# A change to a kernel

A Trainium2 kernel in raw Bass. Each change is traced through the code before it is run; then its result is given, and at the end why.

## The inputs

The reference program's inputs, by name, type and shape:

~~~text
x: float32 [32, 32, 512]
ctx_768: float32 [32, 257, 384]
mask_BxS_bk0: bool [32, 32]
L0_xattn_Wq: float32 [512, 512]
L0_xattn_Wkv: float32 [1024, 384]
L0_attn_Wq: float32 [512, 1024]
L0_attn_bq: float32 [1024]
L0_attn_Wk: float32 [512, 1024]
L0_attn_bk: float32 [1024]
L0_attn_Wv: float32 [512, 1024]
L0_attn_bv: float32 [1024]
L0_attn_Wb: float32 [512, 16]
L0_attn_bb: float32 [16]
L0_attn_Wfd: float32 [512, 16]
L0_attn_bfd: float32 [16]
L0_attn_fast_decay_bias: float32 [16]
L0_attn_Wsd: float32 [512, 16]
L0_attn_bsd: float32 [16]
L0_attn_slow_decay_bias: float32 [16]
L0_attn_Wfg: float32 [512, 16]
L0_attn_bfg: float32 [16]
L0_attn_Wsg: float32 [512, 16]
L0_attn_bsg: float32 [16]
L0_attn_Wg: float32 [512, 1024]
L0_attn_bg: float32 [1024]
L0_attn_onorm_w: float32 [64]
L0_attn_Wo: float32 [1024, 512]
L0_attn_bo: float32 [512]
L0_attn_resonance_flux: float32 []
L0_ffn_router_w: float32 [512, 8]
L0_ffn_gate_proj: float32 [8, 512, 1408]
L0_ffn_up_proj: float32 [8, 512, 1408]
L0_ffn_down_proj: float32 [8, 1408, 512]
~~~

## The kernel

This version passes the check below. Parts that the changes do not touch are left out, as marked.

~~~python
from contextlib import ExitStack
import concourse.bass as bass
from concourse import mybir
F32 = mybir.dt.float32
F32R = mybir.dt.float32r
U8 = mybir.dt.uint8
ALU = mybir.AluOpType
ACT = mybir.ActivationFunctionType
AX = mybir.AxisListType
P = 128
B, N, C = 32, 32, 512
TOK = B * N
NT = TOK // P
# ... lines 14 to 21 left out
HALF = TOK // 2
TH = HALF // P
# ... lines 24 to 26 left out
E, F = 8, 1408
FC = F // P
NG = 5
EPS = 1e-5
class Chain:
    def __init__(self, eng, sem):
        self.eng, self.sem, self.n, self.base = eng, sem, 0, 0
    def link(self, ins):
        self.n += 1
        ins.then_inc(self.sem, 1)
        self.eng.wait_ge(self.sem, self.base + self.n)
def layer_norm(nc, tag, x_nat, xnT, ident, psum, row_scale=None, residual_T=None, before=None, after=None):
    with ExitStack() as ctx:
        sb = lambda name, shape: ctx.enter_context(nc.sbuf_tensor(tag + name, shape, F32))
        sem = lambda name: ctx.enter_context(nc.semaphore(tag + name))
        stats, mv = sb("stats", [P, NT, 6]), sb("mv", [P, NT, 2])
        var, std, rs = sb("var", [P, NT]), sb("std", [P, NT]), sb("rs", [P, NT])
        xn = sb("xn", [P, NT, C])
# ... lines 45 to 47 left out
        with nc.Block() as block:
# ... lines 49 to 57 left out
            def _(dve):
# ... lines 59 to 61 left out
                for t in range(NT):
                    if residual_T is not None:
                        dve.wait_ge(res_ready, t + 1)
                        nc.vector.tensor_tensor(x_nat[:, t, :], x_nat[:, t, :], psum[2 + t % 2], ALU.add).then_inc(added, 1)
                        dve.wait_ge(added, t + 1)
                    ins = nc.vector.bn_stats(stats[:, t, :], x_nat[:, t, :])
                ch.link(ins)
                for t in range(NT):
                    ins = nc.vector.bn_aggr(mv[:, t, :], stats[:, t, :])
                ch.link(ins)
                nc.vector.tensor_scalar(var[:, :], mv[:, :, 1], EPS, None, ALU.add).then_inc(var_ready, 1)
# ... lines 73 to 76 left out
                for t in range(NT):
                    nc.vector.tensor_scalar(xn[:, t, :], x_nat[:, t, :], mv[:, t, 0:1], rs[:, t:t + 1],
                                            ALU.subtract, ALU.mult).then_inc(xn_ready, 1)
            @block.scalar
            def _(act):
                act.wait_ge(var_ready, 1)
                nc.scalar.activation(std[:, :], var[:, :], ACT.Sqrt).then_inc(std_ready, 1)
                for t in range(NT):
                    act.wait_ge(tr_done, t + 1)
                    nc.scalar.copy(xnT[:, :, t * P:(t + 1) * P],
                                   psum[t % 2].rearrange("p (k n) -> p k n", k=KC)).then_inc(copied, 1)
            @block.tensor
            def _(pe):
                if "tensor" in b:
                    b["tensor"](pe)
                if residual_T is not None:
                    for t in range(NT):
# ... lines 94 to 99 left out
                for t in range(NT):
# ... lines 101 to 106 left out
                if after is not None:
                    pe.wait_ge(copied, NT)
                    after(pe)
def cross_attention(nc, d, ps, ident, x_nat, xnT, mask_scale):
    with ExitStack() as ctx:
        sb = lambda name, shape: ctx.enter_context(nc.sbuf_tensor(name, shape, F32))
        sem = lambda name: ctx.enter_context(nc.semaphore(name))
# ... lines 114 to 120 left out
        mask_u8 = ctx.enter_context(nc.sbuf_tensor("mask_u8", [P, NT], U8))
        x_in, w_in, consts, vl_done, vl_copied, vl_out = (sem("x_in"), sem("xw_in"), sem("consts"), sem("vl_done"),
                                                          sem("vl_copied"), sem("vl_out"))
        def load(sp):
            sp.dma_start(x_nat[:, :, :], d["x"].rearrange("(t p) c -> p t c", p=P)).then_inc(x_in, 16)
# ... lines 126 to 132 left out
        def constants(pool):
# ... lines 134 to 136 left out
            nc.gpsimd.affine_select(out=ident[:, :], in_=ident[:, :], compare_op=ALU.not_equal, fill=1.0, base=0,
# ... lines 138 to 154 left out
        layer_norm(nc, "n1_", x_nat, xnT, ident, ps, row_scale=mask_scale[:, :],
# ... lines 156 to 175 left out
        layer_norm(nc, "n2_", x_nat, xnT, ident, ps, residual_T=oT)
def attend(nc, d, ps, ident, wkv, block_mask, qT, oT, vl_out):
    with ExitStack() as ctx:
        sb = lambda name, shape: ctx.enter_context(nc.sbuf_tensor(name, shape, F32))
        sem = lambda name: ctx.enter_context(nc.semaphore(name))
# ... lines 181 to 196 left out
        def batches(eng, step):
            step(0, 0, 0)
            with eng.Fori(0, B // 2 - 1) as i:
# ... lines 200 to 202 left out
        first = lambda b: isinstance(b, int) and b == 0
        with nc.Block() as block:
            @block.sync
            def _(sp):
                def step(b, s):
                    sp.dma_start(ctxT[s][:, :, :], d["ctxT"][bass.ds(b, 1), :, :].rearrange("a (k p) m -> p (a k) m", p=P)
                                 ).then_inc(ctx_in[s], 16)
                    sp.dma_start(v_tail[s][:, :], d["v_last"][bass.ds(b, 1), :]).then_inc(ctx_in[s], 16)
# ... lines 211 to 218 left out
            def _(pe):
                def keys_values(b, s, r):
# ... lines 221 to 228 left out
                    if not (isinstance(b, int) and b < 2):
# ... lines 230 to 241 left out
                def apply(b, s, values_ahead):
# ... lines 243 to 255 left out
                    for c in range(KC):
                        cols = slice(c * P, (c + 1) * P)
                        for m in range(2):
                            pe.matmul(ps[7][:, cols], val[s][:, m, cols], probT[s][:, m, cols], start=(m == 0), stop=False)
                        mm = pe.matmul(ps[7][:, cols], v_tail[s][:, cols], probT_tail[s][:, cols], start=False, stop=True)
# ... lines 261 to 266 left out
                with pe.Fori(0, B // 2 - 1) as i:
# ... lines 268 to 275 left out
            def _(act):
                def step(b, s, r):
                    for c in range(KC):
                        act.wait_ge(k_done, b * KC + c + 1)
                        nc.scalar.copy(kT[s][:, c, :], ps[c][:, 0:M]).then_inc(k_copied, 1)
                    if not (isinstance(b, int) and b < 2):
                        act.wait_ge(o_done, b - 1)
                    for m in range(2):
                        act.wait_ge(v_done, b * 2 + m + 1)
                        nc.scalar.copy(val[s][:, m, :], ps[4 + m]).then_inc(v_copied, 1)
# ... lines 286 to 291 left out
            def _(dve):
                def spread_queries(b, s):
                    if not (isinstance(b, int) and b < 2):
                        dve.wait_ge(s_done, (b - 1) * KC)
                    q = qT[:, :, bass.ds(b * N, N)]
# ... lines 297 to 309 left out
                def take(b, s):
# ... lines 311 to 319 left out
                    nc.vector.tensor_reduce(oT[:, :, bass.ds(b * N, N)], o_masked[:, :, :, :].rearrange("p c h n -> p c n h"),
                                            AX.X, ALU.add).then_inc(o_taken, 1)
# ... lines 322 to 326 left out
                with dve.Fori(0, B // 2 - 1) as i:
# ... lines 328 to 334 left out
def project(nc, d, ps, ident, xnT, v_nat):
    with ExitStack() as ctx:
        sb = lambda name, shape: ctx.enter_context(nc.sbuf_tensor(name, shape, F32))
        sem = lambda name: ctx.enter_context(nc.semaphore(name))
# ... lines 339 to 358 left out
        with nc.Block() as block:
            @block.sync
            def _(sp):
# ... lines 362 to 373 left out
                for t in range(NT):
# ... lines 375 to 383 left out
                for s in range(2):
                    sp.wait_ge(gram_out[s], 16 * NT // 2)
# ... lines 386 to 393 left out
            def tile_cols(t):
                return slice((t % TH) * P, (t % TH + 1) * P)
            @block.tensor
            def _(pe):
                for hf in range(2):
                    cols = slice(hf * HALF, (hf + 1) * HALF)
                    n = hf * JOBS
                    for part in (0, 1, 3, 2):
                        if hf == 0:
                            pe.wait_ge(w_in[part], [64, 16, 16, 16 * (2 * NG + 2)][part])
                        for c in range(HC if part < 3 else 1):
                            if n >= 3:
                                pe.wait_ge(pj_used, n - 2)
                            for k in range(KC):
                                if part < 3:
                                    mm = pe.matmul(ps[PJ_BANK[n % 3]], w[part][:, k, c * P:(c + 1) * P], xnT[:, k, cols],
                                                   start=(k == 0), stop=(k == KC - 1))
                                else:
                                    mm = pe.matmul(ps[PJ_BANK[n % 3]][0:NG * H, :], w_gates[:, k, :], xnT[:, k, cols],
# ... lines 413 to 423 left out
                    for t in range(hf * TH, (hf + 1) * TH):
# ... lines 425 to 447 left out
            def take_pair(eng, copy, a, t, j):
# ... lines 449 to 454 left out
                if j == 6:
                    copy(v_nat[:, t, a * 512:(a + 1) * 512], bank).then_inc(used, 1)
                    return
                for b in range(BT):
# ... lines 459 to 465 left out
                    ins = copy(dst, src)
                ins.then_inc(used, 1)
            @block.vector
            def _(dve):
                dve.wait_ge(w_in[3], 16 * (2 * NG + 2))
                nc.vector.tensor_tensor(g_bias[:, :], g_bias[:, :], g_bias2[:, :], ALU.add).then_inc(bias_done, 1)
                for hf in range(2):
# ... lines 473 to 479 left out
                    for t in range(hf * TH, (hf + 1) * TH):
# ... lines 481 to 483 left out
            def _(act):
                for hf in range(2):
                    cols = slice(hf * HALF, (hf + 1) * HALF)
                    if hf:
                        act.wait_ge(pair_done, hf * TH * PAIRS)
                    n = hf * JOBS
                    for part in (0, 1, 3, 2):
                        for c in range(HC if part < 3 else 1):
                            act.wait_ge(pj_done, n + 1)
                            if part == 3:
                                act.wait_ge(bias_done, 1)
                                nc.scalar.activation(gates[:, cols], ps[PJ_BANK[n % 3]][0:NG * H, :], ACT.Sigmoid,
# ... lines 496 to 501 left out
                    for t in range(hf * TH, (hf + 1) * TH):
                        for j in range(PAIRS):
                            take_pair(act, nc.scalar.copy, 1, t, j)
def recurrence(nc, d, hf):
    with ExitStack() as ctx:
        sb = lambda name, shape: ctx.enter_context(nc.sbuf_tensor(f"{name}_{hf}", shape, F32))
        sem = lambda name: ctx.enter_context(nc.semaphore(f"{name}_{hf}"))
# ... lines 509 to 540 left out
        with nc.Block() as block:
# ... lines 542 to 560 left out
            def _(pool):
# ... lines 562 to 569 left out
                for t in range(N):
# ... lines 571 to 578 left out
                    nc.gpsimd.tensor_tensor(outsum[:, :, 0:m], outs[:, :, 0, 0:m], outs[:, :, 1, 0:m], ALU.add).then_inc(out_done, 1)
# ... lines 580 to 591 left out
            def _(dve):
# ... lines 593 to 599 left out
                ts(rkq[:, :, 0, :], diag(0), 1e-6, None, ALU.add)
                ts(rkq[:, :, 1, :], gt[:, :, NG, :], 1e-6, None, ALU.add).then_inc(sq_ready, 1)
                rf1 = rf[:, 0:1]
                ts(mix[:, 0, 2:3], rf1, 0.0, 1.0, ALU.mult, ALU.add)
                ts(mix[:, 2, 4:5], rf1, 0.0, 1.0, ALU.mult, ALU.add)
# ... lines 605 to 610 left out
                link(ts(mix[:, 1, 3:4], rf1, rf1, 1.0, ALU.mult, ALU.add))
                nc.vector.tensor_copy(mix[:, :, 5:8], mix[:, :, 2:5])
                red(mix[:, :, 8:9], mix[:, :, 2:5], AX.X, ALU.add)
                nc.vector.scalar_tensor_tensor(mix[:, :, 0], mix[:, :, 2], 2.0, mix[:, :, 3], ALU.mult, ALU.add)
                link(nc.vector.scalar_tensor_tensor(mix[:, :, 1], mix[:, :, 4], 2.0, mix[:, :, 3], ALU.mult, ALU.add))
# ... lines 616 to 629 left out
                for i in range(2, 5):
                    for s in range(SG):
                        nc.vector.scalar_tensor_tensor(cf[:, s, :, i], beta[:, s, :], -2.0, kap[:, s, :], ALU.mult, ALU.add)
# ... lines 633 to 640 left out
                for t in range(N):
                    m = 2 * t
                    if t:
# ... lines 644 to 649 left out
                        link(red(pred[:, :, 0:t], prod[:, :, 0:t, 0:m], AX.X, ALU.add))
# ... lines 651 to 656 left out
                        link(red(vp[:, :, 0:t + 1], prod[:, :, 0:t + 1, 0:t], AX.X, ALU.add))
# ... lines 658 to 660 left out
                    if t:
# ... lines 662 to 665 left out
                        link(red(z[:, :, 2:5], dots[:, :, :, 0:t], AX.X, ALU.add))
                    link(tt(zz[:, :, :, :], wz[:, :, t, :, :], bc(z[:, :, None, :], [SG, 3, 9]), ALU.mult))
                    link(red(n2[:, :, :], zz[:, :, :, :], AX.X, ALU.add))
# ... lines 669 to 673 left out
                    nc.vector.scalar_tensor_tensor(psi[u][:, :, 0, 0:w], phi[:, :, 1, 0:w], rf1, phi[:, :, 0, 0:w], ALU.mult, ALU.add)
                    nc.vector.scalar_tensor_tensor(psi[u][:, :, 1, 0:w], phi[:, :, 0, 0:w], rf1, phi[:, :, 1, 0:w], ALU.mult, ALU.add)
# ... lines 676 to 685 left out
def outputs(nc, d, ps, x_nat, xnT, v_nat):
    with ExitStack() as ctx:
        sb = lambda name, shape: ctx.enter_context(nc.sbuf_tensor(name, shape, F32))
        sem = lambda name: ctx.enter_context(nc.semaphore(name))
# ... lines 690 to 700 left out
        ss_done, rms_done, inv_done, normed, y_done, y_used = (sem("ss_done"), sem("rms_done"), sem("oinv_done"), sem("normed"),
                                                               sem("y_done"), sem("y_used"))
        x_bias = sem("x_bias")
        with nc.Block() as block:
            @block.sync
            def _(sp):
# ... lines 707 to 712 left out
                for t in range(NT):
# ... lines 714 to 732 left out
            def _(pe):
# ... lines 734 to 744 left out
                for t in range(NT):
                    s = t % 2
                    pe.wait_ge(t_in[s], 16 * 3 * BT * (t // 2 + 1))
                    if t:
                        pe.wait_ge(y_used, t)
# ... lines 750 to 777 left out
            def _(act):
# ... lines 779 to 784 left out
                for t in range(NT):
                    act.wait_ge(u_done, t + 1)
                    for i in range(BT):
                        nc.scalar.copy(u[:, i, :], ps[i]).then_inc(u_copied, 1)
# ... lines 789 to 803 left out
            def _(dve):
                dve.wait_ge(w_in, 96)
                dve.wait_ge(g_used, 2 * HC)
                for t in range(NT):
                    nc.vector.tensor_tensor(x_nat[:, t, :], x_nat[:, t, :], bo[:, :], ALU.add).then_inc(x_bias, 1)
# ... lines 809 to 818 left out
                    dve.wait_ge(rms_done, 2 * (t + 1))
                    nc.vector.reciprocal(o_rms[:, :, :], o_rms[:, :, :]).then_inc(inv_done, 1)
                    dve.wait_ge(inv_done, t + 1)
                    dve.wait_ge(o_gated, 4 * (t + 1))
                    nc.vector.scalar_tensor_tensor(o_g[:, :, :], o_rms[:, :, :], w_norm[:, 0:1], o_g[:, :, :],
                                                   ALU.mult, ALU.mult).then_inc(normed, 1)
                    dve.wait_ge(y_done, t + 1)
                    dve.wait_ge(x_bias, t + 1)
                    nc.vector.tensor_tensor(x_nat[:, t, :], x_nat[:, t, :], ps[2], ALU.add).then_inc(y_used, 1)
def delta_rule(nc, d, ps, ident, x_nat, xnT):
    with nc.sbuf_tensor("v_nat", [P, NT, H * DK], F32) as v_nat:
        project(nc, d, ps, ident, xnT, v_nat)
        for hf in range(2):
            recurrence(nc, d, hf)
        outputs(nc, d, ps, x_nat, xnT, v_nat)
    layer_norm(nc, "n3_", x_nat, xnT, ident, ps)
SCRATCH = {"v_last": (B, C), "gram": (TOK, H * 3 * N), "gates": ((NG + 1) * H, TOK),
           "coef": (B * H, N * 2 * N), "outw": (B * H, 2 * N * N)}
def route(nc, d, ps, xnT, weight):
    with ExitStack() as ctx:
        sb = lambda name, shape: ctx.enter_context(nc.sbuf_tensor(name, shape, F32))
        sem = lambda name: ctx.enter_context(nc.semaphore(name))
        router = sb("router", [P, KC, E])
        order = sb("order", [P, E])
        s, best, at_best, first = sb("s", [P, NT, E]), sb("best", [P, NT]), sb("at_best", [P, NT, E]), sb("first", [P, NT])
        top, chosen, left, e = sb("top", [P, NT, E]), sb("chosen", [P, NT, E]), sb("left", [P, NT, E]), sb("expd", [P, NT, E])
        total = sb("r_total", [P, NT])
        w_in, consts, scored, own, shifted, exp_done = sem("rt_in"), sem("rt_consts"), sem("scored"), sem("rt_own"), sem("shifted"), sem("rt_exp")
        wide = lambda ap: ap[:, :, None].to_broadcast([P, NT, E])
        with nc.Block() as block:
            @block.sync
            def _(sp):
                sp.dma_start(router[:, :, :], d["router_w"].rearrange("(k p) e -> p k e", p=P)).then_inc(w_in, 16)
            @block.gpsimd
            def _(pool):
                for x in range(E):
                    nc.gpsimd.memset(order[:, x:x + 1], float(E - x)).then_inc(consts, 1)
            @block.tensor
            def _(pe):
                pe.wait_ge(w_in, 16)
                for t in range(NT):
                    for k in range(KC):
                        mm = pe.matmul(ps[0][:, t * E:(t + 1) * E], xnT[:, k, t * P:(t + 1) * P], router[:, k, :],
                                       start=(k == 0), stop=(k == KC - 1))
                mm.then_inc(scored, 1)
            @block.scalar
            def _(act):
                act.wait_ge(shifted, 1)
                nc.scalar.activation(e[:, :, :], e[:, :, :], ACT.Exp).then_inc(exp_done, 1)
            @block.vector
            def _(dve):
                link = Chain(dve, own).link
                tt, red = nc.vector.tensor_tensor, nc.vector.tensor_reduce
                dve.wait_ge(scored, 1)
                dve.wait_ge(consts, E)
                link(nc.vector.tensor_copy(s[:, :, :], ps[0][:, 0:NT * E].rearrange("p (t e) -> p t e", e=E)))
                link(nc.vector.tensor_copy(left[:, :, :], s[:, :, :]))
                for rank in range(2):
                    link(red(best[:, :], left[:, :, :], AX.X, ALU.max))
                    if rank == 0:
                        tt(e[:, :, :], s[:, :, :], wide(best), ALU.subtract).then_inc(shifted, 1)
                    link(tt(at_best[:, :, :], left[:, :, :], wide(best), ALU.is_equal))
                    link(tt(at_best[:, :, :], at_best[:, :, :], order[:, None, :].to_broadcast([P, NT, E]), ALU.mult))
                    link(red(first[:, :], at_best[:, :, :], AX.X, ALU.max))
                    link(tt(top[:, :, :], at_best[:, :, :], wide(first), ALU.is_equal))
                    if rank == 0:
                        link(nc.vector.tensor_copy(chosen[:, :, :], top[:, :, :]))
                        link(nc.vector.scalar_tensor_tensor(left[:, :, :], top[:, :, :], -3e38, left[:, :, :], ALU.mult, ALU.add))
                    else:
                        link(tt(chosen[:, :, :], chosen[:, :, :], top[:, :, :], ALU.add))
                dve.wait_ge(exp_done, 1)
                link(tt(e[:, :, :], e[:, :, :], chosen[:, :, :], ALU.mult))
                link(red(total[:, :], e[:, :, :], AX.X, ALU.add))
                link(nc.vector.reciprocal(total[:, :], total[:, :]))
                link(tt(weight[:, :, :], e[:, :, :], wide(total), ALU.mult))
def experts(nc, d, ps, ident, x_nat, xnT, out):
    with ExitStack() as ctx:
        sb = lambda name, shape, dt=F32: ctx.enter_context(nc.sbuf_tensor(name, shape, dt))
        sem = lambda name: ctx.enter_context(nc.semaphore(name))
        weight = sb("weight", [P, NT, E])
# ... lines 899 to 906 stand in the diff
        h_lo = [sb(f"h_lo{s}", [P, HALF], F32R) for s in range(2)]
        raw_in = [sem(f"raw_in{s}") for s in range(2)]
        xh_done, xl_done, wh_done, wl_done = sem("xh_done"), sem("xl_done"), sem("wh_done"), sem("wl_done")
        gate_done, up_done, silu_done, hid_done, hh_done, hl_done, down_done, y_used, stored = (
            sem("gate_done"), sem("up_done"), sem("silu_done"), sem("hid_done"), sem("hh_done"), sem("hl_done"),
            sem("down_done"), sem("ey_used"), sem("stored"))
        STEPS = 2 * FC
        with nc.Block() as block:
            @block.sync
            def _(sp):
                for g in range(E * STEPS):
                    e, f, s = g // STEPS, g % FC, g % 2
                    if g >= 2:
                        sp.wait_ge(wl_done, g - 1)
                        sp.wait_ge(wh_done, g - 1)
                    cols = slice(f * P, (f + 1) * P)
                    for n, src in enumerate(("gate_proj", "up_proj")):
                        sp.dma_start(raw[s][:, n, :].rearrange("p (k f) -> p k f", k=KC),
                                     d[src][e][:, cols].rearrange("(k p) f -> p k f", p=P)).then_inc(raw_in[s], 16)
                    sp.dma_start(raw[s][:, 2, :], d["down_proj"][e][cols, :]).then_inc(raw_in[s], 16)
                sp.wait_ge(y_used, E * NT + TH)
                sp.dma_start(out.rearrange("b n c -> (b n) c").rearrange("(t p) c -> p t c", p=P), x_nat[:, :, :]).then_inc(stored, 16)
                sp.wait_ge(stored, 16)
# ... lines 930 to 977 stand in the diff
                    nc.scalar.activation(silu[u][:, :], ps[u], ACT.Silu).then_inc(silu_done, 1)
# ... lines 979 to 1004 stand in the diff
                    dve.wait_ge(up_done, base + n + 1)
                    dve.wait_ge(silu_done, base + n + 3)
                    if not (isinstance(base, int) and base + n < 2):
                        dve.wait_ge(down_done, (base + n - 1) * TH)
# ... lines 1009 to 1028 stand in the diff
                    dve.wait_ge(xh_done, k + 1)
# ... lines 1030 to 1039 stand in the diff
        ps = [ctx.enter_context(nc.psum_tensor(f"bank{i}", [P, 512], F32))[:, :] for i in range(8)]
        ident = sb("ident", [P, P])
        x_nat = sb("x_nat", [P, NT, C])
        xnT = sb("xnT", [P, KC, TOK])
        mask_scale = sb("mask_scale", [P, NT])
        cross_attention(nc, d, ps, ident, x_nat, xnT, mask_scale)
        delta_rule(nc, d, ps, ident, x_nat, xnT)
        experts(nc, d, ps, ident, x_nat, xnT, out)
def kernel(**inputs):
    import numpy as np
    import concourse.bacc as bacc
    from concourse.bass_utils import run_bass_kernel_spmd as run
    a = {k: np.asarray(v) for k, v in inputs.items()}
    lay = np.ascontiguousarray
    arrays = {
        "x": lay(a["x"].reshape(TOK, C)),
        "mask": lay(a["mask_BxS_bk0"].reshape(NT, P).T),
        "ctxT": lay(a["ctx_768"].transpose(0, 2, 1)),
        "ctx_last": lay(a["ctx_768"][:, M - 1, :].T),
        "wqT": lay(a["L0_xattn_Wq"].T),
        "wkvT": lay(a["L0_xattn_Wkv"].T),
    }
    for name in ("Wq", "Wk", "Wv", "Wg", "Wo", "Wb", "Wfd", "Wsd", "Wfg", "Wsg"):
        arrays[name] = lay(a["L0_attn_" + name])
    for name in ("bq", "bk", "bv", "bg"):
        arrays[name] = lay(a["L0_attn_" + name].reshape(HC, P).T)
    for name in ("bb", "bfd", "bsd", "bfg", "bsg", "fast_decay_bias", "slow_decay_bias", "onorm_w"):
        arrays[name] = lay(a["L0_attn_" + name].reshape(-1, 1))
    arrays["bo"] = lay(a["L0_attn_bo"].reshape(1, C))
    arrays["rf"] = lay(a["L0_attn_resonance_flux"].reshape(1, 1))
    for name in ("router_w", "gate_proj", "up_proj", "down_proj"):
        arrays[name] = lay(a["L0_ffn_" + name])
    nc = bacc.Bacc("TRN2", target_bir_lowering=False, num_devices=1)
    d = {k: nc.dram_tensor("in_" + k, v.shape, mybir.dt.from_np(v.dtype), kind="ExternalInput").ap()
         for k, v in arrays.items()}
    for name, shape in SCRATCH.items():
        d[name] = nc.dram_tensor("scratch_" + name, shape, F32, kind="Internal").ap()
    out = nc.dram_tensor("out", (B, N, C), F32, kind="ExternalOutput").ap()
    perceiver_layer(nc, d, out)
    r = run(nc, [{"in_" + k: v for k, v in arrays.items()}], core_ids=[0])
    return r.results[0]["out"]
~~~

## The check

Each version is built for the chip and then run in the instruction-level simulator with its race detector on. The run must end, and the outputs must be finite and agree with the reference within bounds. A version can fail by a data race, a semaphore race, a deadlock, NaN or inf, wrong values, a read of memory that it has not written, or a refusal by the build. The simulator fills memory that was never written with NaN and refuses most reads of bytes that still belong to an earlier tile.

## Change 1, to the kernel above

~~~diff
--- before.py
+++ after.py
@@ -899,8 +899,8 @@
         route(nc, d, ps, xnT, weight)
         x_hi, x_lo = sb("x_hi", [P, KC, TOK], F32R), sb("x_lo", [P, KC, TOK], F32R)
         raw = [sb(f"w_raw{s}", [P, 3, 512]) for s in range(2)]
-        w_hi = [sb(f"w_hi{s}", [P, 3, 512], F32R) for s in range(2)]
-        w_lo = [sb(f"w_lo{s}", [P, 3, 512], F32R) for s in range(2)]
+        w_hi = [sb(f"w_hi{s}", [P, 3, 512], F32R) for s in range(4)]
+        w_lo = [sb(f"w_lo{s}", [P, 3, 512], F32R) for s in range(4)]
         silu = [sb(f"silu{s}", [P, HALF]) for s in range(2)]
         hid = [sb(f"hid{s}", [P, HALF]) for s in range(2)]
         h_hi = [sb(f"h_hi{s}", [P, HALF], F32R) for s in range(2)]
@@ -930,48 +930,49 @@
             @block.tensor
             def _(pe):
                 def gate_up(base, n):
-                    hf, u = n // FC, n % 2
+                    hf, u = n // FC % 2, n % 2
                     pe.wait_ge(silu_done, base + n + 1)
                     pe.wait_ge(hid_done, base + n + 1)
                     pe.wait_ge(wh_done, base + n + 1)
                     pe.wait_ge(wl_done, base + n + 1)
                     for w, bank, done in ((0, ps[u], gate_done), (1, ps[2 + u], up_done)):
                         for k in range(KC):
-                            hi, lo = w_hi[u][:, w, k * P:(k + 1) * P], w_lo[u][:, w, k * P:(k + 1) * P]
+                            hi, lo = w_hi[n % 4][:, w, k * P:(k + 1) * P], w_lo[n % 4][:, w, k * P:(k + 1) * P]
                             xh, xl = (x[:, k, hf * HALF:(hf + 1) * HALF] for x in (x_hi, x_lo))
                             pe.matmul(bank, hi, xh, start=(k == 0), stop=False)
                             pe.matmul(bank, hi, xl, start=False, stop=False)
                             mm = pe.matmul(bank, lo, xh, start=False, stop=(k == KC - 1))
                         mm.then_inc(done, 1)
-                def down(base, e, n):
-                    hf, f, u = n // FC, n % FC, n % 2
+                def down(base, pair, n):
+                    half, f, u = n // FC, n % FC, n % 2
                     pe.wait_ge(hh_done, base + n + 1)
                     pe.wait_ge(hl_done, base + n + 1)
                     for j in range(TH):
                         if f == 0:
-                            pe.wait_ge(y_used, e * NT + hf * TH + j + 1)
+                            pe.wait_ge(y_used, pair * 2 * NT + half * TH + j + 1)
                         cols = slice(j * P, (j + 1) * P)
-                        pe.matmul(ps[4 + j], h_hi[u][:, cols], w_hi[u][:, 2, :], start=(f == 0), stop=False)
-                        pe.matmul(ps[4 + j], h_hi[u][:, cols], w_lo[u][:, 2, :], start=False, stop=False)
-                        pe.matmul(ps[4 + j], h_lo[u][:, cols], w_hi[u][:, 2, :], start=False,
+                        pe.matmul(ps[4 + j], h_hi[u][:, cols], w_hi[n % 4][:, 2, :], start=(f == 0), stop=False)
+                        pe.matmul(ps[4 + j], h_hi[u][:, cols], w_lo[n % 4][:, 2, :], start=False, stop=False)
+                        pe.matmul(ps[4 + j], h_lo[u][:, cols], w_hi[n % 4][:, 2, :], start=False,
                                   stop=(f == FC - 1)).then_inc(down_done, 1)
                 pe.wait_ge(xh_done, KC)
                 pe.wait_ge(xl_done, KC)
-                with pe.Fori(0, E) as e:
-                    base = e * STEPS
+                with pe.Fori(0, E // 2) as pair:
+                    base = pair * (2 * STEPS)
                     gate_up(base, 0)
-                    for n in range(STEPS):
-                        if n + 1 < STEPS:
+                    for n in range(2 * STEPS):
+                        if n + 1 < 2 * STEPS:
                             gate_up(base, n + 1)
-                        down(base, e, n)
+                        down(base, pair, n)
             @block.scalar
             def _(act):
                 def split_weights(g, u, r):
-                    act.wait_ge(raw_in[u], (r + 1) * 48)
-                    if not (isinstance(g, int) and g < 2):
-                        act.wait_ge(down_done, (g - 1) * TH)
-                    nc.scalar.copy(w_hi[u][:, :, :], raw[u][:, :, :]).then_inc(wh_done, 1)
-                def hidden(g, u, ahead, r):
+                    act.wait_ge(raw_in[u % 2], (r + 1) * 48)
+                    if not (isinstance(g, int) and g < 4):
+                        act.wait_ge(down_done, (g - 3) * TH)
+                    nc.scalar.copy(w_hi[u][:, :, :], raw[u % 2][:, :, :]).then_inc(wh_done, 1)
+                def hidden(g, v, ahead, r):
+                    u = v % 2
                     act.wait_ge(gate_done, g + 1)
                     if not (isinstance(g, int) and g < 2):
                         act.wait_ge(hid_done, g + 1)
@@ -979,26 +980,26 @@
                     act.wait_ge(hid_done, g + 3)
                     nc.scalar.copy(h_hi[u][:, :], hid[u][:, :]).then_inc(hh_done, 1)
                     if ahead:
-                        split_weights(g + 2, u, r + 1)
+                        split_weights(g + 2, (v + 2) % 4, r + 1)
                 act.sem_inc(silu_done, 2)
                 for k in range(KC):
                     nc.scalar.copy(x_hi[:, k, :], xnT[:, k, :]).then_inc(xh_done, 1)
                 split_weights(0, 0, 0)
                 split_weights(1, 1, 0)
-                hidden(0, 0, True, 0)
-                hidden(1, 1, True, 0)
-                with act.Fori(1, E * STEPS // 2 - 1) as i:
-                    for u in range(2):
-                        hidden(i * 2 + u, u, True, i)
-                for u in range(2):
-                    hidden(E * STEPS - 2 + u, u, False, 0)
+                for v in range(4):
+                    hidden(v, v, True, v // 2)
+                with act.Fori(1, E * STEPS // 4 - 1) as i:
+                    for v in range(4):
+                        hidden(i * 4 + v, v, True, i * 2 + v // 2)
+                for v in range(4):
+                    hidden(E * STEPS - 4 + v, v, v < 2, E * STEPS // 2 - 2 + v // 2)
             @block.vector
             def _(dve):
                 def split_weights(g, u):
                     dve.wait_ge(wh_done, g + 1)
-                    if not (isinstance(g, int) and g < 2):
-                        dve.wait_ge(down_done, (g - 1) * TH)
-                    nc.vector.tensor_tensor(w_lo[u][:, :, :], raw[u][:, :, :], w_hi[u][:, :, :].bitcast(F32),
+                    if not (isinstance(g, int) and g < 4):
+                        dve.wait_ge(down_done, (g - 3) * TH)
+                    nc.vector.tensor_tensor(w_lo[u][:, :, :], raw[u % 2][:, :, :], w_hi[u][:, :, :].bitcast(F32),
                                             ALU.subtract).then_inc(wl_done, 1)
                 def hidden(base, n):
                     u = n % 2
@@ -1009,20 +1010,21 @@
                     nc.vector.tensor_tensor(hid[u][:, :], silu[u][:, :], ps[2 + u], ALU.mult).then_inc(hid_done, 1)
                     dve.wait_ge(hh_done, base + n + 1)
                     nc.vector.tensor_tensor(h_lo[u][:, :], hid[u][:, :], h_hi[u][:, :].bitcast(F32), ALU.subtract).then_inc(hl_done, 1)
-                def add(base, e, hf):
+                def add(base, pair, half):
                     for j in range(TH):
-                        t = hf * TH + j
-                        dve.wait_ge(down_done, (base + (hf + 1) * FC - 1) * TH + j + 1)
-                        nc.vector.scalar_tensor_tensor(x_nat[:, t, :], ps[4 + j], weight[:, t, bass.ds(e, 1)], x_nat[:, t, :],
-                                                       ALU.mult, ALU.add).then_inc(y_used, 1)
-                def expert(base, e, last):
-                    for n in range(STEPS):
+                        t = half % 2 * TH + j
+                        dve.wait_ge(down_done, (base + (half + 1) * FC - 1) * TH + j + 1)
+                        nc.vector.scalar_tensor_tensor(x_nat[:, t, :], ps[4 + j], weight[:, t, bass.ds(pair * 2 + half // 2, 1)],
+                                                       x_nat[:, t, :], ALU.mult, ALU.add).then_inc(y_used, 1)
+                def experts_pair(pair, last):
+                    base = pair * (2 * STEPS)
+                    for n in range(2 * STEPS):
                         hidden(base, n)
-                        if n == FC:
-                            add(base, e, 0)
-                        if not (last and n >= STEPS - 2):
-                            split_weights(base + n + 2, n % 2)
-                    add(base, e, 1)
+                        if n > 0 and n % FC == 0:
+                            add(base, pair, n // FC - 1)
+                        if not (last and n >= 2 * STEPS - 2):
+                            split_weights(base + n + 2, (n + 2) % 4)
+                    add(base, pair, 3)
                 dve.sem_inc(hid_done, 2)
                 dve.sem_inc(y_used, TH)
                 for k in range(KC):
@@ -1030,10 +1032,10 @@
                     nc.vector.tensor_tensor(x_lo[:, k, :], xnT[:, k, :], x_hi[:, k, :].bitcast(F32), ALU.subtract).then_inc(xl_done, 1)
                 split_weights(0, 0)
                 split_weights(1, 1)
-                expert(0, 0, False)
-                with dve.Fori(1, E - 1) as e:
-                    expert(e * STEPS, e, False)
-                expert((E - 1) * STEPS, E - 1, True)
+                experts_pair(0, False)
+                with dve.Fori(1, E // 2 - 1) as pair:
+                    experts_pair(pair, False)
+                experts_pair(E // 2 - 1, True)
 def perceiver_layer(nc, d, out):
     with ExitStack() as ctx:
         sb = lambda name, shape: ctx.enter_context(nc.sbuf_tensor(name, shape, F32))
~~~

### Trace

1. The diff, hunk by hunk.
 - Allocation: `w_hi`, `w_lo` go from two to four tiles each, `[P, 3, 512]` F32R. `raw` stays at two.
 - `gate_up`: weight slot `n % 4`; `hf = n // FC % 2`; banks `ps[u]`, `ps[2 + u]` keep `u = n % 2`.
 - `down`: weight slot `n % 4`; the `y_used` target now uses `pair` and `half`. The PE loop runs `E // 2` trips of `2 * STEPS` steps.
 - Scalar: `split_weights` waits `(g - 3) * TH` on `down_done`, reads `raw[u % 2]`, writes `w_hi[u]`; its loop is unrolled by four.
 - Vector: the same lag for `w_lo`; `add` and `experts_pair` work over four halves.

2. Constants and space. TOK = 1024, NT = 8, HALF = 512, TH = 4, FC = 11, STEPS = 22, so there are 176 steps. The contraction width 512 gives KC = 4. Per partition: `x_nat` 16 KiB, `xnT` 16, `x_hi` and `x_lo` 32, `raw` 12, `w_hi` 24, `w_lo` 24, the silu/hid/h tiles 16, small ones about 1. That is about 141 KiB, against the roughly 208 KiB usable that the Trainium skill gives under "SBUF — State Buffer". There is ample room.

3. Do the slots agree between engines? PE indexes by local `n % 4` with base = pair * 44, and 44 % 4 = 0, so local and global indices agree. Vector writes `(n + 2) % 4` for g = base + n + 2: at n = 42, g = base + 44, slot 0, which PE reads at local n = 0 of the next pair. Scalar passes `(v + 2) % 4` for g = 4i + v + 2. All three name slot g % 4. `raw[u % 2]` matches SP's `s = g % 2`.

4. Scalar trip counts. The prologue does g = 0..3. `act.Fori(1, E * STEPS // 4 - 1)` is `Fori(1, 43)`; the old loop `Fori(1, 87)` followed by a tail at 174 shows that the end is exclusive. So g = 4..171, and the tail does 172..175. Splits run ahead to g + 2: the tail with `v < 2` makes 174 and 175 and no more. Every g in 0..175 is split once.

5. `raw_in` targets. Step g + 2 is load number g // 2 + 2 on its slot, so the target is 48 * (g // 2 + 2). The code calls with r = g // 2: `v // 2`, `i * 2 + v // 2`, and in the tail 86 + v // 2, where 172 // 2 = 86. `split_weights(..., r + 1)` waits `(r + 2) * 48`. For g = 2 the split is of 4, target 144: loads 0, 2 and 4 on slot 0. These agree. Can a later DMA meet an earlier wait? SP issues load g only after `wh_done >= g - 1`, which means that split g - 2 has passed its wait, so at most one load of three DMAs is in flight per slot semaphore and the target is its full count.

6. Is `raw` overwritten early? Load g waits for `wl_done` and `wh_done` at g - 1, both reads of step g - 2, the slot's previous occupant. The reads are complete.

7. Is a weight slot overwritten early? Step g reuses the slot of g - 4. PE makes TH increments per step, so finishing step g - 4 gives (g - 3) * 4, the exact wait. For g = 4 the wait is 4, down(0) finished; for g = 175 it is 688. The guard `g < 4` exempts only the first use of each slot. The other reader of `w_hi[slot]` is Vector's split of g - 4; `gate_up` waits on `wl_done` before any matmul of that step, and so down(g - 4) follows that read. Scalar's overwrite is ordered after both readers.

8. Did the older, tighter `down_done` wait protect something else? The candidate is `h_hi[u]`, which Scalar writes at g and PE reads in down(g - 2). Scalar first passes `act.wait_ge(hid_done, g + 3)`; with the initial 2 that is hid of g, and Vector made hid of g after `dve.wait_ge(down_done, (base + n - 1) * TH)`, the completion of down(g - 2). The order holds through that chain. `h_lo[u]` is covered by the same Vector wait. `silu[u]` is covered by `hid_done >= g + 1`, hid of g - 2. `hid[u]` is rewritten after Vector waited on `hh_done` for step g - 2, and its own subtract is covered by the same Vector wait on `down_done`, since down(g - 2) waits on `hl_done` for that step. Nothing was left uncovered.

9. PSUM. `ps[u]` is rewritten by gate_up(n) after `silu_done >= base + n + 1`, i.e. silu of n - 2, and `ps[2 + u]` after hid of n - 2. Banks 4 to 7: `y_used` starts at 4. Pair 0, half 0 needs j + 1, already met. Half 1 needs 5 + j, which is add 0's j-th increment. Pair 1, half 0 needs 16 + j + 1: 4 + 12 + (j + 1), the j-th increment of add 3. Only one bank use is outstanding at a time, so the targets are exact.

10. `add`. It fires at n = 11, 22, 33 with half 0, 1, 2, and after the loop with half 3. At half 2 of pair 0 it waits (33 - 1) * 4 + j + 1, the last down of step 32 for bank 4 + j. Token tile `t = half % 2 * TH + j` matches PE's `hf`. Expert `pair * 2 + half // 2` is 0, 0, 1, 1, and SP's e = g // 22 changes at g = 22, where half becomes 2. The new read of `weight` stays in columns 0 to 7. The `x_nat` tile written in half 0 and read again in half 2 is ordered through `y_used`, PE and `down_done`.

11. Deadlock at the moved point, n = 22, where add(1) now follows hidden(22). Hidden(22) needs gate_up(22), which PE issues before down(21). Gate_up(22) needs split 22, made at n = 20. Hidden(22) waits for down(20), already behind gate_up(22) in PE order. Scalar's split 23 needs down(19), and its hidden(22) follows. Then add(1) needs down(21), which needs only `hh_done` and `hl_done` of 21. PE next takes gate_up(23), whose split was made at n = 21, and down(22) waits for add(1). No cycle.

12. Pair border. PE ends with down(43) and then starts gate_up of step 44. Splits 44 and 45 come at n = 42 and 43, waiting for down(40) and down(41) at most. Add(3) waits for down(43), which needs nothing from step 44. Vector then enters hidden(44) after gate_up(44). The border moves. `dve.Fori(1, E // 2 - 1)` covers pairs 1 and 2, with 0 and 3 outside; the last pair stops splits at n = 41, g = 175.

13. End and operands. `y_used` finishes at 4 + 4 * 16 = 68, which is what SP awaits. Each matmul group still opens with `start` and ends with `stop` per bank, with the same dtypes and 512 columns. The larger unrolled loops add only instructions of the same form.

14. The riskiest new access is Scalar's and Vector's early overwrite of `w_hi[u]` and `w_lo[u]`; `(g - 3) * TH` closes it exactly. No count, bank or slot came out wrong, so the forecast is that the check is met. The remaining doubt lies in register use for the longer loops.

Verdict before the run: it passes the check (chance of passing: 93 in 100).

### Result

The version passed the check.

## Why change 1 passed

A near version failed with a data race:

~~~text
RaceCondition: Single-core race (core 0)
READ(w_hi0) without proper synchronization with prior op WRITE(w_hi0) which is Activation instruction #835, but this READ is only synchronized with Activation instructions through #834.
Prior Instruction I-10040 : ACT TensorCopy wait:S[down_done]>=R[Activation_tmp_10037] out=[dt.float32r@w_hi0_set:[[1536, 128], [1, 1536]]] in=[dt.float32@w_raw0_set:[[1536, 128], [1, 1536]]]  update:S[wh_done]++1
[cut]
~~~

From that version to this one (the hunks that bear on the fault; one other is left out):

~~~diff
--- before.py
+++ after.py
@@ -944,11 +944,11 @@
                             mm = pe.matmul(bank, lo, xh, start=False, stop=(k == KC - 1))
                         mm.then_inc(done, 1)
-                def down(base, e, n):
-                    hf, f, u = n // FC, n % FC, n % 2
+                def down(base, pair, n):
+                    half, f, u = n // FC, n % FC, n % 2
                     pe.wait_ge(hh_done, base + n + 1)
                     pe.wait_ge(hl_done, base + n + 1)
                     for j in range(TH):
                         if f == 0:
-                            pe.wait_ge(y_used, e * NT + hf * TH + j + 1)
+                            pe.wait_ge(y_used, pair * 2 * NT + half * TH + j + 1)
                         cols = slice(j * P, (j + 1) * P)
                         pe.matmul(ps[4 + j], h_hi[u][:, cols], w_hi[n % 4][:, 2, :], start=(f == 0), stop=False)
@@ -958,11 +958,11 @@
                 pe.wait_ge(xh_done, KC)
                 pe.wait_ge(xl_done, KC)
-                with pe.Fori(0, E) as e:
-                    base = e * STEPS
+                with pe.Fori(0, E // 2) as pair:
+                    base = pair * (2 * STEPS)
                     gate_up(base, 0)
-                    for n in range(STEPS):
-                        if n + 1 < STEPS:
+                    for n in range(2 * STEPS):
+                        if n + 1 < 2 * STEPS:
                             gate_up(base, n + 1)
-                        down(base, e, n)
+                        down(base, pair, n)
             @block.scalar
             def _(act):
@@ -1011,18 +1011,19 @@
                     dve.wait_ge(hh_done, base + n + 1)
                     nc.vector.tensor_tensor(h_lo[u][:, :], hid[u][:, :], h_hi[u][:, :].bitcast(F32), ALU.subtract).then_inc(hl_done, 1)
-                def add(base, e, hf):
+                def add(base, pair, half):
                     for j in range(TH):
-                        t = hf * TH + j
-                        dve.wait_ge(down_done, (base + (hf + 1) * FC - 1) * TH + j + 1)
-                        nc.vector.scalar_tensor_tensor(x_nat[:, t, :], ps[4 + j], weight[:, t, bass.ds(e, 1)], x_nat[:, t, :],
-                                                       ALU.mult, ALU.add).then_inc(y_used, 1)
-                def expert(base, e, last):
-                    for n in range(STEPS):
+                        t = half % 2 * TH + j
+                        dve.wait_ge(down_done, (base + (half + 1) * FC - 1) * TH + j + 1)
+                        nc.vector.scalar_tensor_tensor(x_nat[:, t, :], ps[4 + j], weight[:, t, bass.ds(pair * 2 + half // 2, 1)],
+                                                       x_nat[:, t, :], ALU.mult, ALU.add).then_inc(y_used, 1)
+                def experts_pair(pair, last):
+                    base = pair * (2 * STEPS)
+                    for n in range(2 * STEPS):
                         hidden(base, n)
-                        if n == FC:
-                            add(base, e, 0)
-                        if not (last and n >= STEPS - 2):
+                        if n > 0 and n % FC == 0:
+                            add(base, pair, n // FC - 1)
+                        if not (last and n >= 2 * STEPS - 2):
                             split_weights(base + n + 2, (n + 2) % 4)
-                    add(base, e, 1)
+                    add(base, pair, 3)
                 dve.sem_inc(hid_done, 2)
                 dve.sem_inc(y_used, TH)
@@ -1032,8 +1033,8 @@
                 split_weights(0, 0)
                 split_weights(1, 1)
-                expert(0, 0, False)
-                with dve.Fori(1, E - 1) as e:
-                    expert(e * STEPS, e, False)
-                expert((E - 1) * STEPS, E - 1, True)
+                experts_pair(0, False)
+                with dve.Fori(1, E // 2 - 1) as pair:
+                    experts_pair(pair, False)
+                experts_pair(E // 2 - 1, True)
 def perceiver_layer(nc, d, out):
     with ExitStack() as ctx:
~~~

Slots now rotate by four, while the engines name them differently: Scalar by an argument that follows the global step, `(v + 2) % 4`, Tensor and Vector by the local `n % 4` and `(n + 2) % 4`. They agree only if each loop trip's base is a multiple of 4. `base = pair * (2 * STEPS)` gives 44 per trip, and 44 % 4 = 0.

The near version kept `base = e * STEPS`, 22 per trip, and 22 % 4 = 2. In expert 1 Scalar puts step 22 in slot 2 and step 24 in slot 0, while Tensor reads slot 0 for step 22.

The message names a write to `w_hi0` after a `down_done` wait and a reader ordered only through the preceding Activation instruction. The reader is likely `down` of step 22: its `hh_done` wait covers Scalar's `h_hi` copy, and the next Activation is the split of step 24. The earlier `gate_up` reads of step 22 are ordered before that split by `gate_done` and `hid_done`. Even with ordering, Tensor would use another step's weights (not run).

The rule comes from the code: where other engines follow the global step, a local slot index needs a trip length divisible by the slot count. The message supplies the missing order.

The trace in hindsight. The forecast was right, and step 3 decided it: 44 % 4 = 0 makes local and global slots agree. Step 7 closes the reuse: for step 4 the wait is (4 - 3) * 4 = 4, `down` of step 0 finished, and for step 175 it is 688.

Step 11 is false where it says down(20) is "already behind gate_up(22) in PE order": the loop issues gate_up(21), down(20), gate_up(22), down(21), so down(20) stands ahead of gate_up(22). Its finding of no cycle holds.

The pass settles step 14's doubt about "register use for the longer loops" for the build and the simulator; a chip was not run.

To carry over. When a buffer's slot count rises and some engines index by a loop-local counter while others follow the global step, check that the steps per loop trip divide by the new slot count, and compare the slots at the first trip border.
